# A change to a kernel

A Trainium2 kernel in raw Bass. Each change is traced through the code before it is run; then its result is given, and at the end why.

## The inputs

The reference program's inputs, by name, type and shape:

~~~text
x: float32 [1024, 512]
src: int32 [16384]
dst: int32 [16384]
L0_gnn_W: float32 [512, 512]
L0_gnn_b: float32 [512]
L0_ffn_router_w: float32 [512, 8]
L0_ffn_router_b: float32 [8]
L0_ffn_w1: float32 [8, 512, 1024]
L0_ffn_b1: float32 [8, 1024]
L0_ffn_wg: float32 [8, 1024, 1024]
L0_ffn_bg: float32 [8, 1024]
L0_ffn_wv: float32 [8, 1024, 1024]
L0_ffn_bv: float32 [8, 1024]
L0_ffn_w2: float32 [8, 1024, 512]
L0_ffn_b2: float32 [8, 512]
L1_gnn_wc: float32 [512, 512]
L1_gnn_wn: float32 [512, 512]
L1_gnn_bias: float32 [512]
L1_ffn_Wr: float32 [512, 8]
L1_ffn_br: float32 [8]
L1_ffn_W1: float32 [8, 512, 256]
L1_ffn_W2: float32 [8, 512, 256]
L1_ffn_W3: float32 [8, 256, 512]
~~~

## The kernel

This version passes the check below. Parts that the changes do not touch are left out, as marked.

~~~python
import concourse.bass as bass
from concourse import mybir
from contextlib import ExitStack
def gnn_moe_two_layer_kernel(
    nc, x, src, dst, gnn0_w, gnn0_b, router0_w, router0_b, w1, b1, wg, bg, wv, bv, w2, b2,
    wc, wn, gnn1_b, router1_w, router1_b, e1_w1, e1_w2, e1_w3, out,
):
    f32, bf16, f16, i32 = mybir.dt.float32, mybir.dt.bfloat16, mybir.dt.float16, mybir.dt.int32
    ALU = mybir.AluOpType
    ACT = mybir.ActivationFunctionType
    AX = mybir.AxisListType.X
    ds = bass.ds
    P = 128
    T, D = x.shape
    NT = T // P
    DK = D // P
    EDGES = src.shape[0]
    CG = 4
    NG = EDGES // (CG * P)
    E, _, H = w1.shape
    HK = H // P
    HALF = 512
    H1 = e1_w1.shape[2]
    HK1 = H1 // P
    SLOTS0 = 2 * T // P + E + 1
    SLOTS1 = T // P + E + 1
    NOH = 2
    EPS = 1e-5
    BIG = 1e30
    SPLIT = 2048.0
    W_UP, H_UP, G_UP = 512.0, 4.0, 1.0 / 16
    PIECE = 1024
    W1P, WGP, WVP, W2P = DK * H // PIECE, HK * H // PIECE, HK * H // PIECE, HK * D // PIECE
    UPP, DOWNP = W1P + WGP, WVP + W2P
    EP = UPP + DOWNP
    RING = 6
    ctx = ExitStack()
    with ctx:
        def sb(name, shape, dt=f32):
            return ctx.enter_context(nc.sbuf_tensor(name, shape, dt))
        def sem(name):
            return ctx.enter_context(nc.semaphore(name))
        def dram(name, shape, dt=f32):
            return nc.dram_tensor(name, shape, dt, kind="Internal").ap()
        counts_d = dram("edge_counts", [2, NT, P, T], f16)
        x_saved = dram("x_saved", [T, D])
        slots0_x = dram("slots0_x", [SLOTS0 * P, D])
        slots0_y = dram("slots0_y", [SLOTS0 * P, D])
        slots1_x = dram("slots1_x", [SLOTS1 * P, D])
        slots1_y = dram("slots1_y", [SLOTS1 * P, D])
        X = sb("X", [P, NT, D])
        SPARE = 3 * PIECE // 2
        U = sb("U", [P, (2 * UPP + DOWNP) * PIECE + SPARE])
        R = sb("R", [P, 9216])
        def region(at, *shape, dt=f32):
            n = 1
            for m in shape:
                n *= m
            words = n if dt in (f32, i32) else n // 2
            v = R[:, at:at + words]
            if dt != f32:
                v = v.bitcast(dt)
            if len(shape) == 2:
                v = v.rearrange("p (a b) -> p a b", a=shape[0])
            if len(shape) == 3:
                v = v.rearrange("p (a b c) -> p a b c", a=shape[0], b=shape[1])
            return v
        UH = U[:, :].bitcast(f16)
        UP0, UP1, DOWN = 0, UPP, 2 * UPP
        def place(block):
            return block * PIECE + (SPARE if block >= UP1 else 0)
        def half(block, low, cols):
            second = (1 - low) if UP1 <= block < DOWN else low
            at = 2 * place(block) + second * PIECE
            return UH[:, at + cols.start:at + cols.stop]
        X_flat = X[:, :, :].rearrange("p i d -> p (i d)")
        ring = [X_flat[:, r * PIECE:(r + 1) * PIECE] for r in range(4)] + [region(4096, PIECE), region(4096 + PIECE, PIECE)]
        W1_AT, WG_AT = (UP0, UP1 + WGP), (UP0 + W1P, UP1)
        def up_group(q, g):
            n = UPP // 3
            return (list(range(UP0 + g * n, UP0 + (g + 1) * n)), list(range(UP1 + UPP - 1 - g * n, UP1 + UPP - 1 - (g + 1) * n, -1)))[q]
        def raw_piece(q, block):
            at = place(block) + (1 - 2 * q) * SPARE
            return U[:, at:at + PIECE]
        def load_up(eng, q, g, e):
            blocks = sorted(up_group(q, g))
            w, first = (w1, blocks[0] - W1_AT[q]) if g == 0 else (wg, blocks[0] - WG_AT[q])
            part = w[ds(e, 1), first * P:(first + len(blocks)) * P, :].rearrange("a (k p) c -> p (a k) c", p=P)
            at = place(blocks[0]) + (1 - 2 * q) * SPARE
            to = U[:, at:at + len(blocks) * PIECE].rearrange("p (k c) -> p k c", c=PIECE)
            eng.dma_start(to, part).then_inc(up_in[g], 16)
        half_flat = U[:, 0:UPP * PIECE].bitcast(f16)
        CAB = half_flat[:, 0:2 * NT * T].rearrange("p (m s) -> p m s", s=T)
        wv_flat = U[:, place(DOWN):place(DOWN + WVP)]
        AT = wv_flat[:, 0:NT * T // 2].bitcast(f16).rearrange("p (t s) -> p t s", t=NT)
        split_flat = wv_flat[:, NT * T // 2:NT * T // 2 + NT * D].bitcast(f16)
        XA = split_flat[:, 0:NT * D].rearrange("p (i d) -> p i d", i=NT)
        XB = split_flat[:, NT * D:2 * NT * D].rearrange("p (i d) -> p i d", i=NT)
        w2_flat = U[:, place(DOWN + WVP):place(DOWN + DOWNP)]
        MT = w2_flat.rearrange("p (k t) -> p k t", k=DK)
        XNT = w2_flat.rearrange("p (i k t) -> p i k t", i=NT, k=DK)
        ct_stage = region(0, 2, T)
        ca_stage = region(2048, 2, T, dt=f16)
# ... lines 104 to 109 stand in the diff
        edges_i = region(0, 2, CG * P, dt=i32)[0:NG]
        edges_f = region(1024, 2, CG * P)[0:NG]
        W_raw = region(4352, DK, D)
        WT = region(6400, DK, D)
        bias_bc = region(8448, D)
        iota_h = region(6400, T, dt=f16)
        XN = region(0, NT, D)
        ident = sb("ident", [P, P])
        ones_b = sb("ones_b", [P, P], bf16)
        upper_b = sb("upper_b", [P, P], bf16)
        ones_f = sb("ones_f", [P, 1])
        eps_t = sb("eps_t", [P, 1])
        tile_lo = sb("tile_lo", [P, NT])
        chunk_up = sb("chunk_up", [P, 1])
        chunk_down = sb("chunk_down", [P, 1])
        e_key = sb("e_key", [P, NT, E])
        e_idx = sb("e_idx", [P, NT, E])
        k128 = sb("k128", [P, E, 8])
        before = sb("before", [P, E, E])
        last_tok = sb("last_tok", [P, NT])
        b1T = sb("b1T", [P, E * HK])
        etab = sb("etab", [1, 2 * NT], i32)
        parts = sb("parts", [1, 1], i32)
        rtab = sb("rtab", [1, 2 * E + 1], i32)
        plan = sb("plan", [1, E], i32)
        rtab1 = sb("rtab1", [1, 2 * E + 1], i32)
        expert_of = sb("expert_of", [1, SLOTS1 + 1], i32)
        slot_idx = sb("slot_idx", [P, SLOTS1 + 1, E])
        slot_row = sb("slot_row", [P, SLOTS1 + 1])
        slot_cmp = region(8192, SLOTS1 + 1, E)
        sm = sb("sm", [P, 8, NT])
        mv = sb("mv", [P, NT, 2])
        bst = sb("bst", [P, NT, 6])
        rstd = sb("rstd", [P, NT])
        dinv = sb("dinv", [P, NT])
        wdeg = sb("wdeg", [P, NT])
        dinv_ab = sb("dinv_ab", [P, NT, 2], f16)
        rw_sb = sb("rw_sb", [P, DK, E])
        rb_bc = sb("rb_bc", [P, E])
        rw1_sb = sb("rw1_sb", [P, DK, E])
        rb1_bc = sb("rb1_bc", [P, E])
        rt = region(8704, 6 * NT, E).rearrange("p (a i) e -> p a i e", a=6)
        cmp8 = sb("cmp8", [P, E, 8])
        oh_b = sb("oh_b", [P, NT, E], bf16)
        oh2_b = sb("oh2_b", [P, NT, E], bf16)
        topv = sb("topv", [P, 2, NT])
        gate = sb("gate", [P, 2, NT])
        nexp = sb("nexp", [P, 3, E])
        dest = sb("dest", [P, 2, NT])
        dest_i = sb("dest_i", [P, 2, NT], i32)
        PS = ctx.enter_context(nc.psum_tensor("PS", [P, 8, HALF], f32))
        dve_own, act_own, pool_own, pe_own = sem("dve_own"), sem("act_own"), sem("pool_own"), sem("pe_own")
        own_count = {}
        def after(eng, own, ins):
            own_count[id(own)] = own_count.get(id(own), 0) + 1
            ins.then_inc(own, 1)
            eng.wait_ge(own, own_count[id(own)])
        edges_in, x_in, gnn0_in, r_in, zeros_out = (
            sem(n) for n in "edges_in x_in gnn0_in r_in zeros_out".split())
        up_in = [sem(f"up_in{g}") for g in range(3)]
        ring_in = [sem(f"ring_in{i}") for i in range(RING)]
        hi_done, lo_done = sem("hi_done"), sem("lo_done")
# ... lines 172 to 177 stand in the diff
        cb_made = sem("cb_made")
        counts_out = [sem(f"counts_out{i}") for i in range(2)]
        edge_rows, edge_T_ps, span, span_ps, etab_ready = (
            sem(n) for n in "edge_rows edge_T_ps span span_ps etab_ready".split())
        wt_ps, wt_sb = sem("wt_ps"), sem("wt_sb")
        with nc.Block() as block:
            @block.sync
            def _(sp):
                sp.dma_start(edges_i[:, 0, :], src.rearrange("(k e) -> k e", e=CG * P)).then_inc(edges_in, 16)
                sp.dma_start(edges_i[:, 1, :], dst.rearrange("(k e) -> k e", e=CG * P)).then_inc(edges_in, 16)
                sp.dma_start(W_raw, gnn0_w.rearrange("(o p) d -> p o d", p=P)).then_inc(gnn0_in, 16)
                sp.dma_start(b1_rows[:, :], b1.rearrange("e (j p) -> (e j) p", p=P)).then_inc(gnn0_in, 16)
                sp.dma_start(X[:, :, :], x.rearrange("(i p) d -> p i d", p=P)).then_inc(x_in, 16)
                sp.dma_start(bias_bc, gnn0_b.rearrange("(a d) -> a d", a=1).broadcast_to([P, D])).then_inc(gnn0_in, 16)
                for r_sb, rb, r_dram, rb_dram in ((rw_sb, rb_bc, router0_w, router0_b),
                                                  (rw1_sb, rb1_bc, router1_w, router1_b)):
                    sp.dma_start(r_sb[:, :, :], r_dram.rearrange("(k p) e -> p k e", p=P)).then_inc(r_in, 16)
                    sp.dma_start(rb[:, :], rb_dram.rearrange("(a e) -> a e", a=1).broadcast_to([P, E])).then_inc(r_in, 16)
                sp.wait_ge(consts_ready, 1)
                zeros = zero_b.bitcast(f32).rearrange("p (a d) -> p a d", a=1)
                for slots, n in ((slots0_x, SLOTS0), (slots1_x, SLOTS1)):
                    sp.dma_start(slots.rearrange("(p s) d -> p (s d)", p=P).rearrange("p (m c) -> p m c", c=D // 2),
                                 zeros.broadcast_to([P, 2 * n, D // 2])).then_inc(zeros_out, 16)
                for t in range(NT):
                    sp.wait_ge(counts_copied, t + 1)
                    sp.dma_start(counts_d[0, t], ca_stage[:, t % 2, :]).then_inc(counts_out[t % 2], 16)
                    sp.wait_ge(cb_made, t + 1)
                    sp.dma_start(counts_d[1, t], cb_stage[:, t % 2, :]).then_inc(counts_out[t % 2], 16)
                    if t == 0:
                        for e in range(2):
                            for g in range(3 - e):
                                load_up(sp, e, g, e)
                for i in range(2):
                    sp.wait_ge(counts_out[i], 32 * (NT // 2))
                sp.wait_ge(zeros_out, 32)
            @block.gpsimd
            def _(pool):
                def own(ins):
                    after(pool, pool_own, ins)
                own(nc.gpsimd.memset(ident[:, :], 0.0))
                own(nc.gpsimd.affine_select(out=ident[:, :], in_=ident[:, :], compare_op=ALU.not_equal, fill=1.0,
                                            base=0, pattern=[[-1, P]], channel_multiplier=1))
                own(nc.gpsimd.iota(tile_lo[:, :], [[P, NT]], base=0, channel_multiplier=0,
                                   allow_small_or_imprecise_dtypes=True))
                own(nc.gpsimd.iota(chunk_up[:, :], [[0, 1]], base=1, channel_multiplier=1,
                                   allow_small_or_imprecise_dtypes=True))
# ... lines 224 to 233 stand in the diff
                own(nc.gpsimd.iota(e_key[:, :, :], [[0, NT], [-1, E]], base=E, channel_multiplier=0,
                                   allow_small_or_imprecise_dtypes=True))
                own(nc.gpsimd.iota(e_idx[:, :, :], [[0, NT], [1, E]], base=0, channel_multiplier=0,
                                   allow_small_or_imprecise_dtypes=True))
                own(nc.gpsimd.iota(k128[:, :, :], [[0, E], [P, 8]], base=P, channel_multiplier=0,
                                   allow_small_or_imprecise_dtypes=True))
                own(nc.gpsimd.memset(before[:, :, :], 1.0))
                own(nc.gpsimd.affine_select(out=before[:, :, :], in_=before[:, :, :], compare_op=ALU.is_gt, fill=0.0,
                                            base=0, pattern=[[1, E], [-1, E]], channel_multiplier=0))
                own(nc.gpsimd.iota(slot_idx[:, :, :], [[1, SLOTS1 + 1], [0, E]], base=0, channel_multiplier=0,
                                   allow_small_or_imprecise_dtypes=True))
                own(nc.gpsimd.memset(last_tok[:, :], 0.0))
                own(nc.gpsimd.affine_select(out=last_tok[:, :], in_=last_tok[:, :], compare_op=ALU.not_equal, fill=1.0,
                                            base=-(T - 1), pattern=[[P, NT]], channel_multiplier=1))
                for t in range(NT):
                    pool.wait_ge(counts_copied, t + 1)
                    if t >= 2:
                        pool.wait_ge(counts_out[t % 2], 32 * (t // 2))
                    nc.gpsimd.tensor_tensor(cb_stage[:, t % 2, :], ct_stage[:, t % 2, :], ca_stage[:, t % 2, :],
                                            ALU.subtract).then_inc(cb_made, 1)
                    own(nc.gpsimd.tensor_scalar(AT[:, t, :], ct_stage[:, t % 2, :], 1.0, None, ALU.min))
                    nc.gpsimd.affine_select(out=AT[:, t, t * P:(t + 1) * P], in_=AT[:, t, t * P:(t + 1) * P],
                                            compare_op=ALU.not_equal, fill=1.0, base=0, pattern=[[-1, P]],
                                            channel_multiplier=1).then_inc(at_ready, 1)
            @block.vector
            def _(dve):
                def own(ins):
                    after(dve, dve_own, ins)
                dve.wait_ge(edges_in, 32)
                nc.vector.tensor_copy(edges_f[:, :, :], edges_i[:, :, :]).then_inc(edge_rows, 1)
                dve.wait_ge(edge_rows, 1)
                dve.wait_ge(consts_ready, 1)
                g = slice(0, NG)
                own(nc.vector.tensor_reduce(sm[g, 0, 0:1], edges_f[:, 1, :], AX, ALU.min))
                own(nc.vector.tensor_reduce(sm[g, 0, 1:2], edges_f[:, 1, :], AX, ALU.max))
                own(nc.vector.tensor_scalar(sm[g, 1, :], tile_lo[g, :], sm[g, 0, 1:2], None, ALU.is_le))
                own(nc.vector.tensor_scalar(sm[g, 2, :], tile_lo[g, :], float(P), sm[g, 0, 0:1], ALU.add, ALU.is_gt))
                own(nc.vector.tensor_tensor(sm[g, 1, :], sm[g, 1, :], sm[g, 2, :], ALU.mult))
                nc.vector.tensor_scalar(sm[g, 3, :], sm[g, 1, :], chunk_down[g, 0:1], None, ALU.mult)
                nc.vector.tensor_scalar(sm[g, 4, :], sm[g, 1, :], chunk_up[g, 0:1], None, ALU.mult).then_inc(span, 1)
                dve.wait_ge(edge_T_ps, 1)
                own(nc.vector.tensor_copy(edges_T[:, :, :, :],
                                          PS[:, 0, 0:2 * CG * NG].rearrange("p (a b k) -> p a b k", a=2, b=CG)))
                dve.wait_ge(span_ps, 1)
                own(nc.vector.tensor_reduce(sm[0:NT, 5, 0:1], PS[0:NT, 1, 0:NG], AX, ALU.max))
                own(nc.vector.tensor_reduce(sm[0:NT, 6, 0:1], PS[0:NT, 1, NG:2 * NG], AX, ALU.max))
                own(nc.vector.tensor_scalar(sm[0:NT, 5, 0:1], sm[0:NT, 5, 0:1], -1.0, float(NG), ALU.mult, ALU.add))
# ... lines 281 to 286 stand in the diff
                for t in range(NT):
                    first = dve.value_load(etab[0:1, t:t + 1], min_val=0, max_val=NG - 1)
                    n = dve.value_load(etab[0:1, NT + t:NT + t + 1], min_val=1, max_val=NG)
                    with dve.Fori(0, n) as j:
                        k = nc.s_assert_within(first + j, 0, NG - 1,
                                               skip_runtime_bounds_check_because="a span ends at the last group")
# ... lines 293 to 304 stand in the diff
                pe.wait_ge(consts_ready, 1)
                pe.wait_ge(edge_rows, 1)
                for m in range(2 * CG):
                    last = nc.tensor.transpose(PS[:, 0, m * NG:(m + 1) * NG], edges_f[:, m // CG, m % CG * P:(m % CG + 1) * P],
                                               ident[0:NG, 0:NG])
                last.then_inc(edge_T_ps, 1)
                pe.wait_ge(span, 1)
                nc.tensor.transpose(PS[0:NT, 1, 0:NG], sm[0:NG, 3, :], ident[0:NG, 0:NG])
                nc.tensor.transpose(PS[0:NT, 1, NG:2 * NG], sm[0:NG, 4, :], ident[0:NG, 0:NG]).then_inc(span_ps, 1)
                pe.wait_ge(span, 2)
                nc.tensor.matmul(PS[0:1, 1, 256:256 + NT], sm[0:NT, 5, 0:1], ident[0:NT, 0:NT], start=True, stop=True)
# ... lines 316 to 321 stand in the diff
                        pe.wait_ge(counts_copied, t - 1)
                    acc = [PS[:, 2 + 2 * (t % 2) + b, :] for b in range(2)]
                    for b in range(2):
                        last = nc.tensor.matmul(acc[b], zero_b[:, 0:P], zero_b[:, :], start=True, stop=False,
# ... lines 326 to 344 stand in the diff
                        act.wait_ge(at_ready, t - 1)
                    counts = PS[:, 2 + 2 * (t % 2):4 + 2 * (t % 2), :].rearrange("p a b -> p (a b)")
                    nc.scalar.activation(ct_stage[:, t % 2, :], counts, ACT.Copy)
                    nc.scalar.activation(ca_stage[:, t % 2, :], counts, ACT.Copy).then_inc(counts_copied, 1)
        def norm_stats(own, act_ready, act_done, gathered=False):
            for i in range(0 if gathered else NT):
                nc.vector.bn_stats(bst[:, i, :], X[:, i, :])
            own(nc.vector.tensor_copy(sm[:, 7, 0:1], ones_f[:, :]))
            for i in range(NT):
                last = nc.vector.bn_aggr(mv[:, i, :], bst[:, i, :])
            last.then_inc(act_ready, 1)
        stats0, std0 = sem("stats0"), sem("std0")
        deg_ps, deg_sb, dinv_ready = sem("deg_ps"), sem("deg_sb"), sem("dinv_ready")
        xn_ready, xa_ready = sem("xn_ready"), sem("xa_ready")
        wdeg_ps, xs_ready, mt_ps, mt_sb, out_ps, out_done = (
            sem(n) for n in "wdeg_ps xs_ready mt_ps mt_sb out_ps out_done".split())
        with nc.Block() as block:
            @block.tensor
            def _(pe):
                for i in range(NT):
                    for c in range(NT):
                        last = nc.tensor.matmul(PS[:, 0, i:i + 1], AT[:, c, i * P:(i + 1) * P], ones_b[:, 0:1],
                                                start=(c == 0), stop=(c == NT - 1))
                last.then_inc(deg_ps, 1)
                pe.wait_ge(gnn0_in, 48)
                for dk in range(DK):
                    for o in range(DK):
                        last = nc.tensor.transpose(PS[:, 4 + dk, o * P:(o + 1) * P],
                                                   W_raw[:, o, dk * P:(dk + 1) * P], ident[:, :])
                    last.then_inc(wt_ps, 1)
                pe.wait_ge(gnn0_in, 48)
                nc.tensor.transpose(PS[:, 2, 0:E * HK], b1_rows[:, :], ident[0:E * HK, 0:E * HK]).then_inc(wt_ps, 1)
                pe.wait_ge(dinv_ready, 1)
                for i in range(NT):
                    for c in range(NT):
                        last = nc.tensor.matmul(PS[:, 1, 2 * i:2 * i + 2], AT[:, c, i * P:(i + 1) * P], dinv_ab[:, c, :],
                                                start=(c == 0), stop=(c == NT - 1))
                last.then_inc(wdeg_ps, 1)
                pe.wait_ge(xs_ready, NT)
                for g in range(2 * DK):
                    dk, rh = g // 2, g % 2
                    if g >= 2:
                        pe.wait_ge(mt_sb, g - 1)
                    else:
                        pe.wait_ge(wt_sb, DK + 1)
                    for m, part in enumerate((XA, XB)):
                        for c in range(NT):
                            last = nc.tensor.matmul(PS[:, 2 + g % 2, :], part[:, c, dk * P:(dk + 1) * P],
                                                    AT[:, c, rh * HALF:(rh + 1) * HALF], start=(m == 0 and c == 0),
                                                    stop=(m == 1 and c == NT - 1))
                    last.then_inc(mt_ps, 1)
                pe.wait_ge(mt_sb, 2 * DK)
                for i in range(NT):
                    if i >= 2:
                        pe.wait_ge(out_done, i - 1)
                    for dk in range(DK):
                        last = nc.tensor.matmul(PS[:, 4 + i % 2, :], MT[:, dk, i * P:(i + 1) * P], WT[:, dk, :],
                                                start=(dk == 0), stop=(dk == DK - 1))
                    last.then_inc(out_ps, 1)
            @block.vector
            def _(dve):
                def own(ins):
                    after(dve, dve_own, ins)
                dve.wait_ge(x_in, 16)
                norm_stats(own, stats0, std0)
                dve.wait_ge(deg_ps, 1)
                nc.vector.tensor_copy(sm[:, 0, :], PS[:, 0, 0:NT]).then_inc(deg_sb, 1)
                dve.wait_ge(std0, 2)
                nc.vector.reciprocal(rstd[:, :], sm[:, 1, :])
                own(nc.vector.reciprocal(dinv[:, :], sm[:, 2, :]))
                own(nc.vector.scalar_tensor_tensor(rstd[:, :], rstd[:, :], SPLIT, dinv[:, :], ALU.mult, ALU.mult))
# ... lines 416 to 437 left out
            def _(act):
                act.wait_ge(stats0, 1)
                nc.scalar.activation(sm[:, 1, :], mv[:, :, 1], ACT.Sqrt, bias=eps_t[:, 0:1]).then_inc(std0, 1)
# ... lines 441 to 446 left out
                nc.scalar.activation(b1T[:, :], PS[:, 2, 0:E * HK], ACT.Copy, scale=H_UP).then_inc(wt_sb, 1)
# ... lines 448 to 450 left out
                for g in range(2 * DK):
                    dk, rh = g // 2, g % 2
                    act.wait_ge(mt_ps, g + 1)
                    nc.scalar.activation(MT[:, dk, rh * HALF:(rh + 1) * HALF], PS[:, 2 + g % 2, :], ACT.Copy,
                                         scale=1.0 / SPLIT).then_inc(mt_sb, 1)
# ... lines 456 to 459 left out
        class Norm:
            def __init__(self, n):
                self.stats, self.std, self.normed = sem(f"stats_{n}"), sem(f"std_{n}"), sem(f"normed_{n}")
                self.xnt_ps, self.xnt_sb = sem(f"xnt_ps_{n}"), sem(f"xnt_sb_{n}")
        class Routing(Norm):
            def __init__(self, n):
                super().__init__(n)
                self.logits_ps, self.exp_in, self.exp_out = sem(f"logits_ps_{n}"), sem(f"exp_in_{n}"), sem(f"exp_out_{n}")
                self.mask_ready, self.pos_ps, self.dest_ready = sem(f"mask_ready_{n}"), sem(f"pos_ps_{n}"), sem(f"dest_ready_{n}")
                self.pairs_ready, self.pairs_ps, self.scattered = sem(f"pairs_ready_{n}"), sem(f"pairs_ps_{n}"), sem(f"scattered_{n}")
# ... lines 470 to 478 left out
        def norm_std(act, r):
            act.wait_ge(r.stats, 1)
            nc.scalar.activation(sm[:, 1, :], mv[:, :, 1], ACT.Sqrt, bias=eps_t[:, 0:1]).then_inc(r.std, 1)
# ... lines 482 to 503 left out
        def top_two(own):
            for k in range(2):
                vals = rt[:, 0] if k == 0 else rt[:, 3]
                own(nc.vector.tensor_reduce(topv[:, k, :], vals, AX, ALU.max))
                own(nc.vector.tensor_tensor(rt[:, 4], vals, spread(topv[:, k, :], P, NT, E), ALU.is_equal))
                own(nc.vector.tensor_tensor(rt[:, 4], rt[:, 4], e_key[:, :, :], ALU.mult))
                own(nc.vector.tensor_reduce(sm[:, 0, :], rt[:, 4], AX, ALU.max))
                own(nc.vector.tensor_tensor(rt[:, 1 + k], rt[:, 4], spread(sm[:, 0, :], P, NT, E), ALU.is_equal))
# ... lines 512 to 548 left out
        hT = region(0, 2, HK, P, dt=f16)
        gated = region(1024, H)
        gT = region(2048, 2, HK, P, dt=f16)
        bg_bc = region(6144, H)
        bv_bc = region(7168, H)
        b2_bc = region(8192, D)
        x_slot = region(3072, D)
        xT = region(3584, 2, DK, P, dt=f16)
        y_slot = region(8704, D)
        def load_down(eng, e, i):
            w, rows, first = (wv, P, i) if i < WVP else (w2, 2 * P, i - WVP)
            part = w[ds(e, 1), first * rows:(first + 1) * rows, :].rearrange("a (k p) c -> p (a k) c", p=P)
            to = ring[i % RING].rearrange("p (k c) -> p k c", k=rows // P)
            eng.dma_start(to, part).then_inc(ring_in[i % RING], 16)
        def split_high(piece, block):
            nc.scalar.activation(half(block, 0, range(PIECE)), piece, ACT.Copy, scale=W_UP).then_inc(hi_done, 1)
# ... lines 565 to 603 left out
                def own(ins):
                    after(dve, dve_own, ins)
# ... lines 606 to 653 left out
        (h_ps, xtr_ps, xT_high, xT_ready, h_biased, hT_high, hT_ready, g_ps, v_ps, g_biased, silu_done, v_ready,
         gated_ready, gtr_ps, gT_high, gT_ready, y_ps, y_free, y_sb, y_stored, xg_in) = (
            sem(n) for n in "h_ps xtr_ps xT_high xT_ready h_biased hT_high hT_ready g_ps v_ps g_biased silu_done "
                            "v_ready gated_ready gtr_ps gT_high gT_ready y_ps y_free y_sb y_stored xg_in".split())
        all_stored, counts_in = sem("all_stored"), sem("counts_in")
        y_filled = sem("y_filled")
        def slots_of(eng, tab, e):
            n = eng.value_load(tab[0:1, ds(e, 1)], min_val=1, max_val=NT)
            base = eng.value_load(tab[0:1, ds(E + e, 1)], min_val=0, max_val=SLOTS0 - 3)
            return n, base
        def plan_of(eng, e):
            word = eng.value_load(plan[0:1, ds(e, 1)], min_val=0, max_val=SLOTS0 << 16)
            def field(shift, low, high):
                return nc.s_assert_within(eng.snap((word >> shift) & 15) if shift < 16 else eng.snap(word >> shift), low, high,
                                          skip_runtime_bounds_check_because="route0 packs it so")
            n, base, last = field(12, 1, NT), field(16, 0, SLOTS0 - 3), field(0, 0, 15)
            return n, base, (eng.snap(last & 8), field(8, 0, 15), field(4, 0, 15), last)
        def bank_blocks(bank):
            return PS[:, bank, :].rearrange("p (k t) -> p k t", k=HALF // P)
        with nc.Block() as block:
            @block.sync
            def _(sp):
# ... lines 676 to 681 left out
                total = sp.value_load(rtab[0:1, 2 * E:2 * E + 1], min_val=E, max_val=SLOTS0 - 2)
                with sp.Fori(0, total) as s:
                    sp.sem_inc(y_filled, 16)
                with sp.Fori(total, SLOTS0) as s:
                    sp.dma_start(slots0_y[ds(s * P, P), :], slots0_x[ds(s * P, P), :]).then_inc(y_filled, 16)
                sp.wait_ge(y_filled, SLOTS0 * 16)
                def load_expert(e, q, done):
                    down_pieces(e, range(RING))
                    sp.wait_ge(g_biased, done * 2)
                    sp.dma_start(bg_bc, bg[ds(e, 1), :].broadcast_to([P, H])).then_inc(bias_in, 16)
                    sp.wait_ge(v_ready, done * 2)
                    sp.dma_start(bv_bc, bv[ds(e, 1), :].broadcast_to([P, H])).then_inc(bias_in, 16)
# ... lines 694 to 697 left out
                    sp.dma_start(b2_bc, b2[ds(e, 1), :].broadcast_to([P, D])).then_inc(b2_in, 16)
# ... lines 699 to 701 left out
                with sp.Fori(0, (E - 2) // 2) as pair:
                    for q in (1, 0):
                        e = pair * 2 + (2 - q)
                        done = sp.value_load(rtab[0:1, ds(E + e, 1)], min_val=1, max_val=SLOTS0 - 2)
                        load_expert(e, q, done)
                done = sp.value_load(rtab[0:1, 2 * E - 1:2 * E], min_val=1, max_val=SLOTS0 - 2)
# ... lines 708 to 713 left out
            def _(pool):
                total = pool.value_load(rtab[0:1, 2 * E:2 * E + 1], min_val=E, max_val=SLOTS0 - 2)
                pool.dma_start(x_slot, slots0_x[0:P, :]).then_inc(xg_in, 16)
                with pool.Fori(1, total + 2) as s:
                    pool.wait_ge(xtr_ps, s)
                    pool.dma_start(x_slot, slots0_x[ds(s * P, P), :]).then_inc(xg_in, 16)
            @block.tensor
            def _(pe):
# ... lines 722 to 731 left out
                def gate_or_value(first, n, bank, done, halfway=None):
                    pairs = [(lambda a, k=k: hT[:, a, k, :],
                              lambda b, k=k: half(first + k, b, range(n * HALF, (n + 1) * HALF))) for k in range(HK)]
# ... lines 735 to 738 left out
                def gated_transposes(n):
                    for k in range(4):
                        at = n * HALF + k * P
                        last = nc.tensor.transpose(PS[:, 2 * n, k * P:(k + 1) * P], gated[:, at:at + P], ident[:, :])
# ... lines 743 to 757 left out
                with pe.Fori(0, E // 2) as pair:
                    for q in range(2):
                        e = pair * 2 + q
                        n, base, (_, _, _, last_slot) = plan_of(pe, e)
                        with pe.Fori(0, n) as j:
# ... lines 763 to 794 left out
            def _(dve):
# ... lines 796 to 799 left out
                def hidden_whole(e, s):
                    for h in range(2):
                        dve.wait_ge(h_ps, s * 2 + 1 + h)
                        bias = b1T[:, ds(e * HK + h * 4, 4)].rearrange("p (k a) -> p k a", a=1)
                        nc.vector.scalar_tensor_tensor(bank_blocks(h), bank_blocks(h),
                                                       H_UP / (W_UP * SPLIT), bias.broadcast_to([P, 4, P]),
# ... lines 806 to 817 left out
                dve.sem_inc(y_free, 1)
# ... lines 819 to 823 left out
                with dve.Fori(0, E // 2) as pair:
                    for q in range(2):
# ... lines 826 to 839 left out
                        with dve.Fori(0, n) as j:
# ... lines 841 to 855 left out
                            with dve.If(j == times[3]):
                                hidden_whole(nc.s_assert_within(
                                    e + 1, 1, E - 1, skip_runtime_bounds_check_because="not for the last expert"), s + 1)
# ... lines 859 to 871 left out
                            dve.sem_inc(y_free, 1)
            @block.scalar
            def _(act):
                def high_of_x():
                    nc.scalar.activation(xT[:, 0, :, :], PS[:, 7, :].rearrange("p (k t) -> p k t", k=DK),
                                         ACT.Copy, scale=SPLIT).then_inc(xT_high, 1)
                nc.scalar.activation(sm[:, 7, 0:1], eps_t[:, 0:1], ACT.Silu)
                act.sem_inc(y_stored, 16)
# ... lines 880 to 886 left out
                def high_of_gated(s, h):
                    act.wait_ge(gtr_ps, s * 2 + 1 + h)
                    k = slice(4 * h, 4 * h + 4)
                    nc.scalar.activation(gT[:, 0, k, :], PS[:, 2 * h, :].rearrange("p (k t) -> p k t", k=4),
                                         ACT.Copy, scale=G_UP).then_inc(gT_high, 1)
# ... lines 892 to 895 left out
                with act.Fori(0, E // 2) as pair:
                    for q in range(2):
# ... lines 898 to 902 left out
                        with act.Fori(0, n) as j:
                            s = nc.s_assert_within(base + j, 0, SLOTS0 - 3,
                                                   skip_runtime_bounds_check_because="the slots in use are fewer")
# ... lines 906 to 922 left out
                            act.dma_start(slots0_y[ds(s * P, P), :], y_slot).then_inc(y_stored, 16)
                total = act.value_load(rtab[0:1, 2 * E:2 * E + 1], min_val=E, max_val=SLOTS0 - 2)
                act.wait_ge(y_stored, total * 16 + 16)
                act.sem_inc(all_stored, 1)
# ... lines 927 to 930 left out
        XA1 = half_flat[:, 2 * NT * T:2 * NT * T + NT * D].rearrange("p (i d) -> p i d", i=NT)
        XB1 = half_flat[:, 2 * NT * T + NT * D:2 * NT * T + 2 * NT * D].rearrange("p (i d) -> p i d", i=NT)
        W12 = U[:, 0:E * DK * 2 * H1].rearrange("p (e k h) -> p e k h", e=E, k=DK)
        W3 = U[:, E * DK * 2 * H1:E * (DK * 2 * H1 + HK1 * D)].rearrange("p (e k d) -> p e k d", e=E, k=HK1)
        wc_sb = region(4096, DK, D)
        wn_sb = region(6144, DK, D)
        bias1_bc = region(8192, D)
        picked_in = [sem(f"picked_in{i}") for i in range(NT)]
        gnn1_in, mix1_in = (sem(n) for n in "gnn1_in mix1_in".split())
        indeg_ps, ut_ps, ut_sb, out1_ps, out1_done = (
            sem(n) for n in "indeg_ps ut_ps ut_sb out1_ps out1_done".split())
        mid = Norm("mid")
        cb_ready, cb_ps, parts_ready, ut_part = (sem(n) for n in "cb_ready cb_ps parts_ready ut_part".split())
        parts_f = rt[:, 0, 0, :]
        any_left = rt[:, 1, 0, 0:1]
        abs_out = half_flat[:, 2 * NT * T:3 * NT * T]
        zeros_f = region(8960, HALF // 2)
        zeros_h = region(8960, HALF, dt=bf16)
        with nc.Block() as block:
# ... lines 950 to 965 left out
                def own(ins):
                    after(dve, dve_own, ins)
# ... lines 968 to 995 left out
            def _(pe):
# ... lines 997 to 1007 left out
                n_parts = pe.value_load(parts[0:1, 0:1], min_val=1, max_val=2)
                pe.wait_ge(xs_ready, 2 * NT)
                for g in range(2 * DK):
# ... lines 1011 to 1015 left out
                    with pe.Fori(0, n_parts) as m:
                        for x_part in (XA1, XB1):
                            for c in range(NT):
                                last = nc.tensor.matmul(PS[:, 2 + g % 2, :], x_part[:, c, dk * P:(dk + 1) * P],
                                                        CAB[:, ds(m * NT + c, 1), rh * HALF:(rh + 1) * HALF], start=False,
# ... lines 1021 to 1023 left out
                    pe.sem_inc(ut_ps, 1)
# ... lines 1025 to 1038 left out
            def _(act):
                act.wait_ge(counts_in, 16)
                nc.scalar.activation(abs_out, CAB[:, NT:2 * NT, :].rearrange("p t s -> p (t s)"), ACT.Abs,
                                     accum_out=any_left[:, 0:1]).then_inc(cb_ready, 1)
                norm_std(act, mid)
                for i in range(NT):
                    act.wait_ge(mid.normed, i + 1)
                    nc.scalar.activation(XA1[:, i, :], XN[:, i, :], ACT.Copy, scale=SPLIT).then_inc(xa_ready, 1)
                xnt_copies(act, mid, XNT1)
                for g in range(2 * DK):
                    dk, rh = g // 2, g % 2
                    act.wait_ge(ut_ps, g + 1)
                    nc.scalar.activation(MT[:, dk, rh * HALF:(rh + 1) * HALF], PS[:, 2 + g % 2, :], ACT.Copy,
                                         scale=1.0 / SPLIT).then_inc(ut_sb, 1)
# ... lines 1053 to 1055 left out
        with nc.Block() as block:
# ... lines 1057 to 1064 left out
            def _(dve):
                def own(ins):
                    after(dve, dve_own, ins)
# ... lines 1068 to 1082 left out
                own(nc.vector.tensor_scalar(nexp[:, 0:2, :], nexp[:, 0:2, :], float(T), None, ALU.is_ge))
# ... lines 1084 to 1092 left out
                own(nc.vector.tensor_tensor(rt[:, 5], e_idx[:, :, :], spread(sm[:, 0, :], P, NT, E), ALU.is_equal))
# ... lines 1094 to 1125 left out
        x1_slot = region(4096, D)
        x1T = region(4608, DK, P)
        y1_slot = region(5120, D)
        left = region(5632, H1)
        act_in = region(5888, H1)
        act_out = region(6144, H1)
        aT = region(6400, HK1, P)
        (ab_ps, x1tr_ps, x1T_ready, left_ready, prod_ready, gelu_done, atr_ps, aT_ready, y1_ps, y1_sb,
         y1_stored, x1_in) = (
            sem(n) for n in "ab_ps x1tr_ps x1T_ready left_ready prod_ready gelu_done atr_ps aT_ready y1_ps y1_sb "
                            "y1_stored x1_in".split())
        with nc.Block() as block:
            @block.sync
            def _(sp):
                total = sp.value_load(rtab1[0:1, 2 * E:2 * E + 1], min_val=E, max_val=SLOTS1 - 2)
                sp.sem_inc(y1_stored, 16)
                with sp.Fori(0, total) as s:
                    sp.wait_ge(y1_sb, s + 2)
                    sp.dma_start(slots1_y[ds(s * P, P), :], y1_slot).then_inc(y1_stored, 16)
                    sp.sem_inc(y_filled, 16)
                with sp.Fori(total, SLOTS1) as s:
                    sp.dma_start(slots1_y[ds(s * P, P), :], slots1_x[ds(s * P, P), :]).then_inc(y_filled, 16)
                sp.wait_ge(y_filled, (SLOTS0 + SLOTS1) * 16)
                sp.wait_ge(y1_stored, total * 16 + 16)
                sp.sem_inc(all_stored, 1)
            @block.gpsimd
            def _(pool):
                total = pool.value_load(rtab1[0:1, 2 * E:2 * E + 1], min_val=E, max_val=SLOTS1 - 2)
                pool.dma_start(x1_slot, slots1_x[0:P, :]).then_inc(x1_in, 16)
                with pool.Fori(1, total + 2) as s:
                    pool.wait_ge(x1tr_ps, s)
                    pool.dma_start(x1_slot, slots1_x[ds(s * P, P), :]).then_inc(x1_in, 16)
            @block.tensor
            def _(pe):
# ... lines 1160 to 1163 left out
                def up(e, s):
                    for k in range(DK):
                        last = nc.tensor.matmul(PS[:, ds(s % 2 + 4, 1), :], x1T[:, k, :], W12[:, ds(e, 1), k, :],
# ... lines 1167 to 1175 left out
                total = pe.value_load(rtab1[0:1, 2 * E:2 * E + 1], min_val=E, max_val=SLOTS1 - 2)
                with pe.Fori(0, total) as s:
                    here = pe.value_load(expert_of[0:1, ds(s, 1)], min_val=0, max_val=E - 1)
                    ahead = pe.value_load(expert_of[0:1, ds(s + 1, 1)], min_val=0, max_val=E - 1)
# ... lines 1180 to 1189 left out
                    for k in range(HK1):
                        last = nc.tensor.matmul(PS[:, 2, :], aT[:, k, :], W3[:, ds(here, 1), k, :],
# ... lines 1192 to 1194 left out
            def _(dve):
# ... lines 1196 to 1202 left out
                total = dve.value_load(rtab1[0:1, 2 * E:2 * E + 1], min_val=E, max_val=SLOTS1 - 2)
                with dve.Fori(0, total) as s:
                    dve.wait_ge(ab_ps, s + 1)
                    nc.vector.tensor_copy(left, PS[:, ds(s % 2 + 4, 1), 0:H1]).then_inc(left_ready, 1)
                    dve.wait_ge(left_ready, s + 1)
                    nc.vector.tensor_tensor(act_in, PS[:, ds(s % 2 + 4, 1), H1:2 * H1], left, ALU.mult).then_inc(prod_ready, 1)
# ... lines 1209 to 1214 left out
            def _(act):
                nc.scalar.activation(sm[:, 7, 0:1], eps_t[:, 0:1], ACT.Gelu)
                act.sem_inc(y1_sb, 1)
                total = act.value_load(rtab1[0:1, 2 * E:2 * E + 1], min_val=E, max_val=SLOTS1 - 2)
                with act.Fori(0, total) as s:
# ... lines 1220 to 1224 left out
        final_x, stored = sem("final_x"), sem("stored")
# ... lines 1226 to 1234 left out
                def own(ins):
                    after(dve, dve_own, ins)
# ... lines 1237 to 1270 left out
~~~

## The check

Each version is built for the chip and then run in the instruction-level simulator with its race detector on. The run must end, and the outputs must be finite and agree with the reference within bounds. A version can fail by a data race, a semaphore race, a deadlock, NaN or inf, wrong values, a read of memory that it has not written, or a refusal by the build. The simulator fills memory that was never written with NaN and refuses most reads of bytes that still belong to an earlier tile.

## Change 1, to the kernel above

~~~diff
--- before.py
+++ after.py
@@ -104,6 +104,8 @@
         cb_stage = split_flat[:, 0:2 * T].rearrange("p (a s) -> p a s", a=2)
         oh_src = w2_flat[:, 0:NOH * CG * T // 2].bitcast(bf16).rearrange("p (a b n) -> p a b n", a=NOH, b=CG)
         oh_dst = region(3072, NOH, CG, P, dt=bf16)
+        last_neg = region(4224, NG)
+        distance = region(7168, T, dt=f16)
         edges_T = region(3584, 2, CG, NG)
         b1_rows = region(3840, P)[0:E * HK]
         zero_b = region(3968, HALF, dt=bf16)
@@ -172,6 +174,7 @@
         bias_in, b2_in = sem("bias_in"), sem("b2_in")
         x_moved = sem("x_moved")
         consts_ready = sem("consts_ready")
+        oh_last = sem("oh_last")
         oh_free = [sem(f"oh_free{t}") for t in range(NT)]
         oh_ready = [sem(f"oh_ready{t}") for t in range(NT)]
         counts_copied, at_ready = sem("counts_copied"), sem("at_ready")
@@ -224,10 +227,10 @@
                 own(nc.gpsimd.iota(chunk_down[:, :], [[0, 1]], base=NG, channel_multiplier=-1,
                                    allow_small_or_imprecise_dtypes=True))
                 own(nc.gpsimd.memset(zero_b, 0.0))
+                own(nc.gpsimd.memset(ones_f[:, :], 1.0))
                 nc.gpsimd.iota(iota_h[:, :], [[1, T]], base=0, channel_multiplier=0,
                                allow_small_or_imprecise_dtypes=True).then_inc(consts_ready, 1)
                 own(nc.gpsimd.memset(ones_b[:, :], 1.0))
-                own(nc.gpsimd.memset(ones_f[:, :], 1.0))
                 own(nc.gpsimd.memset(eps_t[:, :], EPS))
                 own(nc.gpsimd.affine_select(out=upper_b[:, :], in_=ones_b[:, :], compare_op=ALU.is_gt, fill=0.0,
                                             base=0, pattern=[[1, P]], channel_multiplier=-1))
@@ -281,6 +284,7 @@
                 own(nc.vector.tensor_scalar(sm[0:NT, 5, 0:1], sm[0:NT, 5, 0:1], float(NG - 1), None, ALU.min))
                 own(nc.vector.tensor_tensor(sm[0:NT, 6, 0:1], sm[0:NT, 6, 0:1], sm[0:NT, 5, 0:1], ALU.subtract))
                 nc.vector.tensor_scalar(sm[0:NT, 6, 0:1], sm[0:NT, 6, 0:1], 1.0, None, ALU.max).then_inc(span, 1)
+                own(nc.vector.tensor_scalar(last_neg[:, :], edges_T[:, 0, CG - 1, :], -1.0, None, ALU.mult))
                 dve.wait_ge(span_ps, 2)
                 nc.vector.tensor_copy(etab[0:1, :], PS[0:1, 1, 256:256 + 2 * NT]).then_inc(etab_ready, 1)
                 dve.wait_ge(etab_ready, 1)
@@ -293,12 +297,13 @@
                         dve.wait_ge(oh_free[t], j + 1)
                         buf = dve.snap(j % NOH)
                         for c in range(CG):
-                            nc.vector.tensor_scalar(oh_dst[:, ds(buf, 1), c, :],
+                            last = nc.vector.tensor_scalar(oh_dst[:, ds(buf, 1), c, :],
                                                     iota_h[:, t * P:(t + 1) * P].rearrange("p (a n) -> p a n", a=1),
                                                     edges_T[:, 1, c, ds(k, 1)], None, ALU.is_equal)
-                            last = nc.vector.tensor_scalar(oh_src[:, ds(buf, 1), c, :],
-                                                           iota_h[:, :].rearrange("p (a n) -> p a n", a=1),
-                                                           edges_T[:, 0, c, ds(k, 1)], None, ALU.is_equal)
+                            if c < CG - 1:
+                                last = nc.vector.tensor_scalar(oh_src[:, ds(buf, 1), c, :],
+                                                               iota_h[:, :].rearrange("p (a n) -> p a n", a=1),
+                                                               edges_T[:, 0, c, ds(k, 1)], None, ALU.is_equal)
                         last.then_inc(oh_ready[t], 1)
             @block.tensor
             def _(pe):
@@ -316,6 +321,7 @@
                 nc.tensor.matmul(PS[0:1, 1, 256 + NT:256 + 2 * NT], sm[0:NT, 6, 0:1], ident[0:NT, 0:NT],
                                  start=True, stop=True).then_inc(span_ps, 1)
                 pe.wait_ge(etab_ready, 1)
+                gone = 0
                 for t in range(NT):
                     n = pe.value_load(etab[0:1, NT + t:NT + t + 1], min_val=1, max_val=NG)
                     if t >= 2:
@@ -326,19 +332,36 @@
                                                 skip_group_check=True)
                     last.then_inc(oh_free[t], NOH)
                     with pe.Fori(0, n) as j:
+                        buf = pe.snap(j % NOH)
                         pe.wait_ge(oh_ready[t], j + 1)
-                        buf = pe.snap(j % NOH)
+                        pe.wait_ge(oh_last, j + (gone + 2))
                         for c in range(CG):
                             for b in range(2):
                                 last = nc.tensor.matmul(acc[b], oh_dst[:, ds(buf, 1), c, :],
                                                         oh_src[:, ds(buf, 1), c, b * HALF:(b + 1) * HALF], start=False,
                                                         stop=True, skip_group_check=True)
                         last.then_inc(oh_free[t], 1)
+                    gone = pe.snap(gone + n)
             @block.scalar
             def _(act):
+                act.sem_inc(oh_last, 1)
                 act.wait_ge(etab_ready, 1)
+                gone = 0
                 for t in range(NT):
+                    first = act.value_load(etab[0:1, t:t + 1], min_val=0, max_val=NG - 1)
                     n = act.value_load(etab[0:1, NT + t:NT + t + 1], min_val=1, max_val=NG)
+                    with act.Fori(0, n) as j:
+                        k = nc.s_assert_within(first + j, 0, NG - 1,
+                                               skip_runtime_bounds_check_because="a span ends at the last group")
+                        act.wait_ge(oh_free[t], j + 1)
+                        buf = act.snap(j % NOH)
+                        act.wait_ge(oh_last, j + (gone + 1))
+                        nc.scalar.activation(distance[:, :], iota_h[:, :], ACT.Abs, bias=last_neg[:, ds(k, 1)]
+                                             ).then_inc(act_own, 1)
+                        act.wait_ge(act_own, j + (gone + 1))
+                        nc.scalar.activation(oh_src[:, ds(buf, 1), CG - 1, :].rearrange("p a n -> p (a n)"), distance[:, :],
+                                             ACT.Relu, bias=ones_f[:, 0:1], scale=-1.0).then_inc(oh_last, 1)
+                    gone = act.snap(gone + n)
                     act.wait_ge(oh_free[t], n + NOH)
                     if t >= 2:
                         act.wait_ge(counts_out[t % 2], 32 * (t // 2))
~~~

### Trace

**1. Hunks in order.**
- Names: `last_neg` is fp32 [P, NG] at word 4224 of R. `distance` is f16 [P, T] at word 7168.
- New semaphore `oh_last`.
- Pool: `memset(ones_f)` moves ahead of the `iota_h` iota that raises `consts_ready`.
- Vector: writes `last_neg` = -src of chunk CG-1, before the etab copy.
- Vector loop: the c = CG-1 `oh_src` write is dropped. `oh_ready[t]` now rides on the last `oh_dst` write.
- PE: `buf` snap moves up, a wait on `oh_last` is added, and a running count `gone` is kept.
- ACT: one `sem_inc`, then per t a loop of Abs into `distance` and Relu into `oh_src[..., CG-1, :]`, with waits on `oh_free`, `oh_last` and `act_own`.

**2. Shapes.** `acc` has two banks of HALF = 512 columns against `oh_src` slices of T, so T = 1024 and NT = 8. `PS[:, 4 + dk, ...]` and `WT` fit D = 512, DK = 4. `edges_T = region(3584, 2, CG, NG)` must end by `b1_rows` at 3840, so 8·NG ≤ 256 and NG ≤ 32.

**3. Do the new R areas overlap live bytes?** `zero_b` has 512 bf16 values, or 256 words: 3968 to 4224. `W_raw` starts at 4352. `last_neg` takes at most 4224 to 4256, in the gap. `iota_h` covers 6400 to 6912. `distance` covers 7168 to 7680. `W_raw` ends at 6400 and `bias_bc` begins at 8448. `WT`, 6400 to 8448, overlaps `distance`, but the first printed use of `WT` belongs to the second `nc.Block()`, as it already must for `iota_h` in the same span. The first block's stages sit at 0 to 3072 and `oh_dst` at 3072 to 3584. The `ring` views at 4096 and up are filled by `load_down`, defined for the expert phase; the first block's `load_up` writes U. No live neighbour is hit.

**4. Are `ones_f` and `iota_h` written before ACT reads them?** ACT waits `etab_ready`. Vector passes `dve.wait_ge(consts_ready, 1)` long before the copy that raises it. On Pool, `own(memset(ones_f))` waits for its own completion before the iota that increments `consts_ready`. The chain is Pool, Vector, ACT, so both are covered. In its old place `ones_f` would have come after that increment; the move is what orders it.

**5. Is `last_neg` complete and from finished data?** `edges_T` is written with `own(...)`, which waits before the later instructions. `own(tensor_scalar(last_neg ...))` waits too, and stands before `tensor_copy(etab...).then_inc(etab_ready, 1)`. ACT's wait on `etab_ready` therefore sees the whole of it, on all 128 partitions, for every k below NG.

**6. Could `own_count` be thrown off by `act_own`?** The increments on `act_own` are the Abs instructions, counted at run time, and `after` would count from zero at trace time. That would matter if some later ACT code called `after(act, act_own, ...)`. The printed `own` helpers use `dve_own` and `pool_own` only; parts of ACT bodies are left out, and nothing printed shows such a call.

**7. ACT loop, first trips.** Start: `sem_inc` makes `oh_last` 1.
- t = 0, j = 0, gone = 0: PE's zero matmuls put `oh_free[0]` at NOH = 2, so the wait for 1 passes. The wait for `oh_last` 1 passes. Abs runs, and `act_own` reaches 1, matching the wait for 0+0+1. Relu makes `oh_last` 2.
- j = 1: wait `oh_last` ≥ 2 means Relu 0 has finished reading `distance`, so Abs may overwrite it. `act_own` 2, then `oh_last` 3.
- j = 2: `oh_free[0]` ≥ 3 needs the matmuls of j = 0, the last readers of buffer 0.
- The last j = n-1 leaves `oh_last` at n+1, and `gone` = n. At t = 1, j = 0 the waits are `oh_last` ≥ n+1 and `act_own` ≥ n+1, which fit.

The Trainium skill's scalar page names a stale accumulator output read by the next operation as a same-engine hazard; here each write-read pair has its semaphore, and so does the write after read.

**8. PE side.** At j it waits `oh_ready[t]` ≥ j+1 and `oh_last` ≥ j+gone+2. For t = 0, j = 0 that is 2, exactly Relu 0. For t = 1, j = 0 it is n+2, the first Relu of t = 1. For t = 7 the same offset holds with the sum of the earlier n. Only ACT increments `oh_last`, and each increment waits for the one before, so a threshold has one meaning.

**9. Buffer reuse across t.** At t+1, j = 0, ACT writes buffer 0 after `oh_free[t+1]` ≥ 1. That comes from PE's zero matmuls, issued after the matmuls of t. The tensor page states that matmuls complete in program order, so the last readers of t are done.

**10. Can ACT's new duty block the ring?** ACT at t issues every Relu, then waits `oh_free[t]` ≥ n+NOH, then copies counts. PE at t needs Relu j and Vector's write j; neither needs the copy of t. PE at t ≥ 2 needs `counts_copied` ≥ t-1, meaning tile t-2 copied, which ACT finished before starting t. Pool needs only earlier copies. For t = 2, PE wants one copy, made at ACT's t = 0; no cycle forms. Less overlap, but progress.

**11. Vector's changed `last`.** For c = 3 only `oh_dst` is written, and it carries `oh_ready`. Earlier `oh_src` writes on Vector precede it in the strict FIFO queue, as the PSUM page calls it. ACT's and Vector's slices of `oh_src` are disjoint (c = 3 against 0 to 2). Every slice the matmul reads has a writer.

**12. Values.** iota minus src is an integer of size at most 1023, exact in f16, so `distance` is exact. Relu(1 - distance) gives 1 at equality and 0 elsewhere, exact in bf16. The Trainium skill's scalar page lists Abs and Relu as fillers in every table set.

**13. Legality.** Bias operands are [P, 1] fp32 in SBUF; scale is an immediate. The output AP [P, 1, T] folds to [P, T]. `0 + n` mixes an int on the left with a runtime value, and `ds(E + e, 1)` already does that. Register-held bias offset: Vector takes `edges_T[..., ds(k, 1)]` likewise; the Trainium skill does not say ACT refuses one. One extra semaphore, with the printed names under the 256 on the core, of which some are reserved.

**14. Weighing.** No failing step was found. The riskiest access is ACT's reuse of the single `distance` buffer and of `oh_src` chunk 3, closed by `act.wait_ge(oh_last, j + (gone + 1))` and `act.wait_ge(oh_free[t], j + 1)`. The leftover doubt is unseen use of `act_own` and the dynamic bias. The forecast is a pass.

Verdict before the run: it passes the check (chance of passing: 85 in 100).

### Result

The version passed the check.

## Why change 1 passed

A near version failed with a data race:

~~~text
RaceCondition: Single-core race (core 0)
WRITE(R) without proper synchronization with prior op WRITE(R) that updates gnn0_in to 48, but this WRITE only waited on gnn0_in >= 0. The prior op is SDMA packets on HWDGE queue of SP (qSPDynamicHW) engines 0,1,2,3,4,5,6,7,8,9,10,11,12,13,14,15 (#5 on engine 0).
Prior Instruction I-57 :  SP DMACopy out=[dt.float32@R_set+8448:[[9216, 128], [1, 512]]] in=[dt.float32@in_L0_gnn_b_dram_set:[[0, 128], [1, 512]]] queue=qSPDynamicHW mode=Copy oob_is_err=True cce_op=AluOpType.bypass single_packet=False ant_dge_precooked=True  update:S[gnn0_in]+=16
[cut]
~~~

From that version to this one (the hunks that bear on the fault; 6 others are left out):

~~~diff
--- before.py
+++ after.py
@@ -106,5 +106,5 @@
         oh_dst = region(3072, NOH, CG, P, dt=bf16)
         last_neg = region(4224, NG)
-        distance = region(8192, T, dt=f16)
+        distance = region(7168, T, dt=f16)
         edges_T = region(3584, 2, CG, NG)
         b1_rows = region(3840, P)[0:E * HK]
~~~

The easiest place to break is where `distance` sits in R. SP loads R in the first block without waiting for `distance`: `edges_i` at words 0 to 1024, `W_raw` at 4352 to 6400, `b1_rows` from 3840, and `bias_bc` at 8448 to 8960. Here `distance = region(7168, T, dt=f16)` takes 512 words, 7168 to 7680, between `iota_h` (6400 to 6912) and `bias_bc`, so no load touches it. `WT` covers the same words, but its first printed use comes in the second block.

The near version had `distance = region(8192, T, dt=f16)`, words 8192 to 8704. The upper 256 words, from 8448, are also the lower half of `bias_bc`. The message names I-57, the copy to `R_set+8448` with `[1, 512]`, as the prior write, which raises `gnn0_in` to 48, the third of three 16s. The later WRITE waited only for `gnn0_in >= 0`. That instruction is cut off; it is likely the ACT Abs into `distance`, whose waits `etab_ready`, `oh_free` and `act_own` say nothing about `gnn0_in`.

The deciding rule comes from the message and the code: an engine's write to bytes that one of SP's earlier loads also writes needs a wait from which that load's completion follows, or different bytes. The move gives different bytes. The near version's other differing lines were not run alone, so this message tests none of them.

On a chip. No chip run of this version is shown, and a pass in the simulator leaves that open.

The trace in hindsight. The forecast was right. Step 3 decided it: `distance` at 7168 to 7680 against `bias_bc` at 8448; recounted, both hold. Step 7 is false in "The Trainium skill's scalar page names a stale accumulator": the measurement is on the VectorE page. Step 10 is false in "Pool needs only earlier copies": Pool at t waits `counts_copied` for t + 1, the copy of t itself, and from t = 2 also `counts_out`; still no cycle. Step 11 takes completion of Vector's earlier writes from queue order, a guess. Step 6 rested on left-out ACT lines, step 3 on left-out `WT` writers, and step 13 on the builder accepting a run-time bias offset; the pass settles these for the build and the simulator only.

To carry over. When a change adds a scratch view at a fixed offset in a shared buffer, add up its end in words and compare it with every view that a DMA fills in the same block, since that load may carry no wait towards the new writer.
